# A change to a kernel

A Trainium2 kernel in raw Bass. Each change is traced through the code before it is run; then its result is given, and at the end why.

## The inputs

From the reference program:

~~~python
kernel_name = 'mk_gnn_resnorm_d1_gnn_r8_9aa351'
~~~

The reference program's inputs, by name, type and shape:

~~~text
x: float32 [4096, 512]
src: int32 [131072]
dst: int32 [131072]
edge_attr_8: float32 [131072, 8]
L0_gnn_Wq: float32 [512, 512]
L0_gnn_bq: float32 [512]
L0_gnn_Wk: float32 [512, 512]
L0_gnn_bk: float32 [512]
L0_gnn_Wv: float32 [512, 512]
L0_gnn_bv: float32 [512]
L0_gnn_Wo: float32 [512, 512]
L0_gnn_bo: float32 [512]
L0_gnn_ln1_g: float32 [512]
L0_gnn_ln1_b: float32 [512]
L0_gnn_ln2_g: float32 [512]
L0_gnn_ln2_b: float32 [512]
L0_gnn_W1: float32 [512, 1024]
L0_gnn_b1: float32 [1024]
L0_gnn_W2: float32 [1024, 512]
L0_gnn_b2: float32 [512]
~~~

## The kernel

This version passes the check below. Parts that the changes do not touch are left out, as marked.

~~~python
from contextlib import ExitStack
import concourse.bass as bass
from concourse import mybir
F32 = mybir.dt.float32
BF16 = mybir.dt.bfloat16
I32 = mybir.dt.int32
I16 = mybir.dt.int16
ALU = mybir.AluOpType
ACT = mybir.ActivationFunctionType
AX = mybir.AxisListType
P = 128
HEADS = 8
GROUP = 8
SUB = GROUP // 2
STREAMS = 8
SIDE = STREAMS // 2
REC = 12
LO = 64
EPS = 1e-5
PAIRS = GROUP // 2
PEEL = 5
RING = 3
FRONT = PEEL * GROUP
PAD_BIAS = -3.0e38
FLOOR = -1.0e38
TINY = 1.0e-30
HBUF = 4
RESET_AT = 240
SEED = float(0x5F3759DF - (1 << 31))
WHOLE = 12582912.0
NO_COL = 1 << 20
def layer_kernel(nc, x, src, dst, edge_bias, Wq, bq, Wk, bk, Wv, bv, Wo, bo, ln1_g, ln1_b,
                 ln2_g, ln2_b, W1, b1, W2, b2, out):
    L, C = x.shape
    E = src.shape[0]
    HID = W1.shape[1]
    D = C // HEADS
    NT = L // P
    KT = C // P
    HT = HID // P
    HI = L // LO
    COLS = E // P
    STEPS = COLS // STREAMS
    SPI = STEPS // NT
    TB = COLS // P
    RPP = L // P
    NAREA = (E // GROUP + 6 * L) // PEEL
    NBLK = NAREA * PEEL
    SH = SUB * HEADS
    FOLD = P // SH
    PADN = 80
    SCALE = float(D) ** -0.5
# ... lines 53 to 56 left out
    srcT = nc.dram_tensor("srcT", [COLS, P], I16, kind="Internal").ap()
    hiT = nc.dram_tensor("hiT", [COLS, P], I16, kind="Internal").ap()
    records = nc.dram_tensor("records", [NBLK * GROUP, REC], F32, kind="Internal").ap()
    row_info = nc.dram_tensor("row_info", [L, 4], F32, kind="Internal").ap()
    row_key = nc.dram_tensor("row_key", [L], F32, kind="Internal").ap()
    bias_rows = nc.dram_tensor("bias_rows", [3, 3 * C], BF16, kind="Internal").ap()
    q_rows = nc.dram_tensor("q_rows", [L, C], F32, kind="Internal").ap()
    x_rows = nc.dram_tensor("x_rows", [L, 2 * C], F32, kind="Internal").ap()
    kv = nc.dram_tensor("kv", [L, 2 * C], F32, kind="Internal").ap()
    blocks = records.rearrange("(n g) r -> n (g r)", g=GROUP)
    areas = records.rearrange("(n g) r -> n (g r)", g=FRONT)
    with ExitStack() as ctx:
        def sb(name, shape, dt=F32):
            return ctx.enter_context(nc.sbuf_tensor(name, shape, dt))
        def sem(name):
            return ctx.enter_context(nc.semaphore(name))
        HALF = GROUP * 2 * C
        region_a = sb("region_a", [P, RING * HALF])
        KV = [region_a[:, r * HALF:(r + 1) * HALF].rearrange("p (s c) -> p s c", s=GROUP) for r in range(RING)]
        pos_a = [0]
        def early(words):
            v = region_a[:, pos_a[0]:pos_a[0] + words]
            pos_a[0] += words
            return v
        edge_sb = early(COLS * HEADS)
        src_f, hi_f = (early(COLS) for _ in range(2))
        hi_b, lo_b = (early(COLS // 2).bitcast(BF16) for _ in range(2))
# ... lines 84 to 97 left out
        REGION_C = 17536
        region_c = sb("region_c", [P, REGION_C])
        pos_c = [0]
        def part(words):
            v = region_c[:, pos_c[0]:pos_c[0] + words]
            pos_c[0] += words
            return v
# ... lines 105 to 131 left out
        info_sb = part(RPP * 4).rearrange("p (j w) -> p j w", w=4)
        rec_w = [part(STREAMS * REC).rearrange("p (s r) -> p s r", s=STREAMS) for _ in range(2)]
        rank_w, base_w = part(STREAMS), part(STREAMS)
        used_sort = pos_c[0]
        pos_c[0] = 0
        row_q = part(2 * C)
        rec_all = part(4 * FRONT * REC).rearrange("p (s r) -> p s r", r=REC)
        x_w = part(2 * C)
        turned_in, turned_out = part(C), part(C)
        att, z2n = turned_in, turned_in
        attT, z2T = turned_out, part(C)
        s_all, z2 = part(2 * C), part(C)
        hT = part(HID)
        prods = part(GROUP * C).rearrange("p (s c) -> p s c", s=GROUP)
        vw = part(GROUP * C).rearrange("p (s c) -> p s c", s=GROUP)
        scT_sb, vT_sb = part(2 * P), part(C)
        assert max(used_sort, pos_c[0]) <= REGION_C
        pos_i = [sb(f"pos_i{i}", [P, STREAMS], I32) for i in range(2)]
        part_i = sb("part_i", [P, 1], I32)
        part_f = sb("part_f", [P, 1])
        side_i = sb("side_i", [P, 1], I32)
        side_f = sb("side_f", [P, 1])
        ones_bf = sb("ones_bf", [3, P], BF16)
        ident = sb("ident", [P, P])
        fold = sb("fold", [P, SH])
        quarter_f = sb("quarter_f", [P, 1])
        quarter_i = sb("quarter_i", [P, 1], I32)
        eps_t = sb("eps_t", [P, 1])
        offs = sb("offs", [HI, 1])
        ng_f = sb("ng_f", [NT, 1])
        ng_i = sb("ng_i", [NT, 1], I32)
# ... lines 163 to 181 left out
        cols = [sb(f"cols{r}", [P, GROUP], I32) for r in range(RING)]
        out_idx = sb("out_idx", [P, 1], I32)
        sc = sb("sc", [P, GROUP + 1, HEADS])
        pr = sb("pr", [P, GROUP + 2, HEADS])
        m_run = sb("m_run", [P, HEADS])
        l_run = sb("l_run", [P, HEADS])
        l_inv = sb("l_inv", [P, HEADS])
        singles = [ctx.enter_context(nc.psum_tensor(f"bank{i}", [P, 512], F32)) for i in range(4)]
        wide_ps = [ctx.enter_context(nc.psum_tensor(f"wide{b}", [P, 2, 512], F32)) for b in range(2)]
        bank = [singles[0], wide_ps[1][:, 0, :], singles[1], singles[2], singles[3], wide_ps[0][:, 0, :], wide_ps[0][:, 1, :], wide_ps[1][:, 1, :]]
        hist_ps = bank[3][0:HI, :]
        count_ps = bank[0][:, 0:SIDE * LO]
        turn_ps = bank[2]
        rows_ps = bank[0][:, SIDE * LO:SIDE * LO + NT * 4]
        qkv_ps = [bank[3], bank[4], bank[3]]
        scT_ps, sc_ps = bank[0][:, 0:2 * P], bank[0][:, 2 * P:2 * P + 2 * SH]
        vT_ps, acc_ps = bank[1], bank[7]
        wo_ps, q_ps = turn_ps, bank[3]
        h_ps = bank[5:7]
        y_ps, pv_ps = h_ps[0], bank[4][:, 0:(GROUP - 4) * HEADS].rearrange("p (s h) -> p s h", h=HEADS)
        names = """kv00 kv01 kv02 kv03 kv10 kv11 kv12 kv13 kv20 kv21 kv22 kv23 more_loaded rec_loaded src_loaded edges_loaded weights_loaded consts_a pad_ready
            table_cleared bias_cut bias_out bias_in hist_in hist_turned keys_ready turned turned_sb turned_out onehots_free onehots_ready hist_done prefix_in
            prefix_out info_ready info_out keys_loaded srcb0 srcb1 srcb_used hit_ready g_done sel_free oh1_ready
            counted1 table_ready pos_ready rec_ready scat0 scat1 x_loaded stats1 std1 z1_ready z1_turned z1_sb x_out
            qkv_done qkv_sb qkv_out place_ready placed rows_ready ng_turned ng_ready ng_out phase1_dve phase1_act
            phase1_pe weights2 q_loaded xb_ready xb_loaded cols_ready cols_free row_ready prods_a prods_b scT_ready
            scT_sb_ready sc_summed sc_ready p_ready v_pair0 v_pair1 v_pair2 v_pair3 summed0 summed1 summed2 summed3 landed0 landed1 landed2 landed3 vT_sb_ready acc_ready acc_taken
            att_ready att_turned
            att_sb wo_done z2_ready z2_turned z2_sb h_done0 h_done1 h_act0 h_act1 h_ready0 h_ready1 y_done y_taken out_ready out_sent consts_c
            s_ready quiet restarted pool_held dve_held sp_held""".split()
        S = {n: sem(n) for n in names}
        SRCB = [S["srcb0"], S["srcb1"]]
        SCAT = [S["scat0"], S["scat1"]]
        DMA_COUNTS = [S[f"kv{r}{pair}"] for r in range(RING) for pair in range(PAIRS)] + [S["more_loaded"]]
        H_ACT, H_READY = [S["h_act0"], S["h_act1"]], [S["h_ready0"], S["h_ready1"]]
        H_DONE = [S["h_done0"], S["h_done1"]]
        LANDED = [S[f"landed{pair}"] for pair in range(PAIRS)]
        V_READY = [S[f"v_pair{pair}"] for pair in range(PAIRS)]
        SUMMED = [S[f"summed{pair}"] for pair in range(PAIRS)]
        PRODS = [S["prods_a"], S["prods_b"]]
        KVS = [[S[f"kv{h}{pair}"] for pair in range(PAIRS)] for h in range(RING)]
        block = ctx.enter_context(nc.Block())
        def load_count(eng, t):
            return eng.value_load(counts[0:1, bass.ds(t, 1)], min_val=3, max_val=NBLK)
        def count_after(eng, t):
            return load_count(eng, eng.snap(nc.s_assert_within(t + 1, 1, NT, skip_runtime_bounds_check_because="t is a tile")))
        def tiles(eng):
            if eng.engine == mybir.EngineType.PE:
                return nc.Fori(0, NT, engines=[eng.engine], hint_back_edge=True)
            return nc.Fori(0, NT, engines=[eng.engine], head_slot={eng.engine: 0})
        def further(eng, n, body):
            with eng.If(n > 3):
                with nc.Fori(3, n, engines=[eng.engine], head_slot={eng.engine: 0} if eng.engine == mybir.EngineType.PE else None) as i:
                    body(i)
            eng.nop()
        @block.sync
        def _(sp):
# ... lines 239 to 277 left out
            def load_chunks(st, b):
                sp.wait_ge(S["srcb_used"], st + 1)
                sp.dma_start(srcb[b], chunk[bass.ds(st, 1), :].broadcast_to([P, STREAMS * P])).then_inc(SRCB[b], 16)
                for side in range(2):
                    of = slice(side * SIDE * P, (side + 1) * SIDE * P)
                    sp.dma_start(hib[b][side * HI:(side + 1) * HI, :], chunk_hi[bass.ds(st, 1), of].broadcast_to([HI, SIDE * P])).then_inc(SRCB[b], 16)
# ... lines 284 to 286 left out
            with tiles(sp) as it:
                sp.wait_ge(S["xb_ready"], it + 1)
                sp.dma_start(x_rows[bass.ts(it, P), :], xb_row).then_inc(S["x_out"], 16)
                for j in range(2, SPI):
# ... lines 291 to 302 left out
            with nc.allow_non_contiguous_dma(reason="one word a tile"):
                sp.wait_ge(S["ng_ready"], 1)
                sp.dma_start(counts[0:1, 0:NT], ng_i[:, :]).then_inc(S["ng_out"], 16)
            sp.wait_ge(S["phase1_pe"], 1)
            sp.wait_ge(S["phase1_dve"], 1)
            sp.dma_start(Wo_sb, Wo.rearrange("(k p) n -> p k n", p=P)).then_inc(S["weights2"], 16)
            sp.dma_start(W1_sb, W1.rearrange("(k p) n -> p k n", p=P)).then_inc(S["weights2"], 16)
            sp.dma_start(W2_sb, W2.rearrange("(k p) n -> p k n", p=P)).then_inc(S["weights2"], 16)
            sp.wait_ge(S["ng_out"], 16)
            ring, since, need, n_resets, count, coming = (
# ... lines 313 to 315 left out
            sp.sem_inc(S["cols_free"], 2)
            def arrived(r):
# ... lines 318 to 327 left out
                for pair in range(PAIRS):
                    sp.wait_ge(KVS[r][pair], sp.snap(need))
                    sp.sem_inc(LANDED[pair], 1)
                sp.sem_inc(S["cols_free"], 1)
# ... lines 332 to 346 left out
        def _(pool):
            def hold(semaphore, value):
                pool.wait_ge(semaphore, value)
                pool.sem_inc(S["pool_held"], 1)
            pool.iota(iota_i[:, :], pattern=[[1, P]], base=0, channel_multiplier=0).then_inc(S["consts_a"], 1)
            pool.iota(part_i[:, :], pattern=[[0, 1]], base=0, channel_multiplier=1).then_inc(S["consts_a"], 1)
            pool.iota(rid_i[:, :], pattern=[[1, LO]], base=0, channel_multiplier=LO).then_inc(S["consts_a"], 1)
            pool.memset(pad_rec[:, :, 0:HEADS], PAD_BIAS).then_inc(S["pad_ready"], 1)
            pool.memset(pad_rec[:, :, HEADS:HEADS + 1].bitcast(I32), NO_COL).then_inc(S["pad_ready"], 1)
            pool.memset(pad_rec[:, :, HEADS + 1:REC], 0.0).then_inc(S["pad_ready"], 1)
            pool.memset(rec_w[0][:, :, HEADS + 1:REC], 0.0).then_inc(S["consts_c"], 1)
            pool.memset(rec_w[1][:, :, HEADS + 1:REC], 0.0).then_inc(S["consts_c"], 1)
            pool.memset(region_a[:, used_early:], 0.0).then_inc(S["consts_c"], 1)
            pool.wait_ge(S["consts_c"], 3)
# ... lines 361 to 374 left out
            pool.wait_ge(S["ng_out"], 16)
            pool.wait_ge(S["phase1_pe"], 1)
            pool.wait_ge(S["rows_ready"], 1)
            names = "groups now ring side off page_left late pages since n_resets n_late n_row n_sent n_x count ahead left".split()
# ... lines 379 to 383 left out
            def take_rows(to, of):
                pool.tensor_copy(to, of).then_inc(S["row_ready"], 1)
                pool.reg_add(n_row, n_row, 1)
                hold(S["row_ready"], pool.snap(n_row))
            def load_tile(u):
                pool.indirect_dma_start(rec_all[:, u * FRONT:(u + 1) * FRONT, :].rearrange("p s r -> p (s r)"), None, areas,
                                        bass.IndirectOffsetOnAxis(ap=row_w[:, 1:2].bitcast(I32), axis=0)).then_inc(S["rec_loaded"], 16)
                pool.indirect_dma_start(row_q[:, u * C:(u + 1) * C], None, q_rows,
                                        bass.IndirectOffsetOnAxis(ap=row_w[:, 0:1].bitcast(I32), axis=0)).then_inc(S["q_loaded"], 16)
            def load_x(u):
                take_rows(row_x[:, :], tile_row(u)[:, 0:1])
                pool.indirect_dma_start(x_w, None, x_rows, bass.IndirectOffsetOnAxis(ap=row_x[:, 0:1], axis=0)).then_inc(S["xb_loaded"], 16)
            def send(u):
                pool.indirect_dma_start(out, bass.IndirectOffsetOnAxis(ap=out_idx[:, 0:1], axis=0), s_all[:, u * C:(u + 1) * C], None).then_inc(S["out_sent"], 16)
            def tile_row(u):
                return row_all[:, u, :].rearrange("p a w -> p (a w)").bitcast(I32)
            def late_page(t):
                take_rows(row_l[:, :].bitcast(I32), tile_row(bass.ds(t, 1)))
                with pool.If(pool.snap(pages) > 0):
                    pool.tensor_scalar(page[:, :], page[:, :], 1.0, None, ALU.add).then_inc(S["row_ready"], 1)
                with pool.Else():
                    pool.memset(page[:, :], 1.0).then_inc(S["row_ready"], 1)
                pool.reg_add(pages, pages, 1)
                pool.reg_add(n_row, n_row, 1)
                hold(S["row_ready"], pool.snap(n_row))
                pool.tensor_scalar(past[:, :], row_l[:, 2:3], page[:, 0:1], float(NAREA - 1), ALU.is_le, ALU.mult).then_inc(S["row_ready"], 1)
                pool.reg_add(n_row, n_row, 1)
                hold(S["row_ready"], pool.snap(n_row))
                pool.tensor_scalar(area_i[:, :], row_l[:, 1:2].bitcast(I32), page[:, 0:1], past[:, 0:1], ALU.add, ALU.max).then_inc(S["row_ready"], 1)
                pool.reg_add(n_row, n_row, 1)
                hold(S["row_ready"], pool.snap(n_row))
                pool.reg_add(n_late, n_late, 1)
                def load(at):
                    pool.indirect_dma_start(rec_all[:, at * FRONT:(at + 1) * FRONT, :].rearrange("p s r -> p (s r)"), None, areas,
                                            bass.IndirectOffsetOnAxis(ap=area_i[:, 0:1], axis=0)).then_inc(S["more_loaded"], 16)
# ... lines 419 to 426 left out
            def reset():
                with pool.If(pool.snap(since) >= RESET_AT):
                    pool.reg_add(n_resets, n_resets, 1)
                    hold(S["quiet"], pool.snap(n_resets))
                    pool.drain()
                    pool.dma_reset(range(DMA_COUNTS[0].num, DMA_COUNTS[-1].num + 1))
                    pool.sem_clear(range(DMA_COUNTS[0].num, DMA_COUNTS[-1].num + 1))
                    pool.reg_mov(n_late, 0)
                    pool.reg_mov(since, 0)
                    pool.drain().then_inc(S["restarted"], 1)
                pool.reg_add(since, since, 1)
            def take_cols(r, of):
                pool.tensor_copy(cols[r][:, :], rec_all[:, bass.ds(pool.snap(of, min_val=0, max_val=4 * FRONT - GROUP), GROUP), HEADS].bitcast(I32)
                                 ).then_inc(S["cols_ready"], 1)
            def gathers(r):
                if r == 0:
# ... lines 443 to 461 left out
            def tail_rows(t):
                with pool.If(t > 3):
                    pool.reg_add(n_sent, n_sent, 1)
                    hold(S["out_ready"], pool.snap(n_sent))
                    with pool.If(pool.snap(side) > 0):
                        send(1)
                    with pool.Else():
                        send(0)
                pool.nop()
            def tail_input(t):
                with pool.If(t > 1):
                    pool.reg_add(n_x, n_x, 1)
                    hold(S["s_ready"], pool.snap(n_x))
                    load_x(bass.ds(pool.snap(nc.s_assert_within(t - 2, 0, NT - 3, skip_runtime_bounds_check_because="the If has t > 1")), 1))
                pool.nop()
            def next_tile(t):
                with pool.If(t < NT - 1):
                    hold(S["q_loaded"], t * 16 + 16)
                    coming = pool.snap(nc.s_assert_within(t + 1, 1, NT - 1, skip_runtime_bounds_check_because="the If has t < NT - 1"))
                    take_rows(row_w[:, :].bitcast(I32), tile_row(bass.ds(coming, 1)))
                    with pool.If(pool.snap(side) > 0):
                        load_tile(0)
                    with pool.Else():
                        load_tile(1)
                    pool.reg_mov(count, load_count(pool, coming))
                pool.nop()
# ... lines 488 to 530 left out
        def _(act):
# ... lines 532 to 541 left out
            with tiles(act) as it:
                def table(j):
                    st = it * SPI + j
                    act.wait_ge(S["counted1"], st + 1)
                    act.wait_ge(S["g_done"], st)
                    act.copy(table_sb, count_ps).then_inc(S["table_ready"], 1)
                def fill(j):
                    st = it * SPI + j
                    act.wait_ge(SCAT[j % 2], (it * (SPI // 2) + j // 2) * 16 * STREAMS)
                    act.copy(rec_w[j % 2][:, :, 0:HEADS],
                             edge_sb[:, bass.ds(st * (STREAMS * HEADS), STREAMS * HEADS)].rearrange("p (s h) -> p s h", s=STREAMS)
                             )
                    act.copy(rec_w[j % 2][:, :, HEADS:HEADS + 1].rearrange("p s o -> p (s o)").bitcast(I32),
                             dst_i[:, bass.ds(st * STREAMS, STREAMS)]).then_inc(S["rec_ready"], 1)
                act.wait_ge(S["stats1"], it + 1)
                act.activation(std[:, :], mv[:, 1:2], ACT.Sqrt, bias=eps_t[:, :]).then_inc(S["std1"], 1)
                table(0)
                fill(0)
# ... lines 560 to 565 left out
                def keep(w):
                    act.wait_ge(S["qkv_done"], it * 3 + w + 1)
                    act.activation(rows[w], qkv_ps[w][:, :], ACT.Copy, scale=SCALE if w == 0 else 1.0).then_inc(S["qkv_sb"], 1)
# ... lines 569 to 590 left out
            def take_scT():
                act.wait_ge(S["scT_ready"], now)
                act.wait_ge(S["sc_summed"], groups)
                act.copy(scT_sb, scT_ps).then_inc(S["scT_sb_ready"], 1)
            def take_vT():
                act.wait_ge(SUMMED[3], now)
                act.wait_ge(S["acc_ready"], groups)
                act.copy(vT_sb, vT_ps[:, :]).then_inc(S["vT_sb_ready"], 1)
            def exponents():
                act.wait_ge(S["sc_ready"], now)
                act.activation(pv_ps, sc[:, 3:GROUP - 1, :], ACT.Exp)
                act.activation(pr[:, 0:GROUP + 1, :], sc[:, :, :], ACT.Exp).then_inc(S["p_ready"], 1)
                act.drain()
            def weigh(pair, reg, freed, t=None, first=False):
                v_part = region_a[:, bass.ds(act.snap(reg, min_val=0, max_val=(RING - 1) * HALF), HALF)].rearrange("p (s c) -> p s c", s=GROUP)
                act.wait_ge(SUMMED[pair], freed)
                for s in (2 * pair, 2 * pair + 1):
                    if s == 1:
                        if first:
                            with act.If(t > 0):
                                take_vT()
                        else:
                            take_vT()
                    for hd in range(HEADS):
                        of = slice(hd * D, (hd + 1) * D)
                        last = act.activation(vw[:, s, of], v_part[:, s, C + hd * D:C + (hd + 1) * D], ACT.Copy, scale=pr[:, s + 1, hd:hd + 1])
                last.then_inc(V_READY[pair], 1)
            def turn_att(k):
                act.wait_ge(S["att_turned"], k)
                act.copy(attT, turn_ps[:, :]).then_inc(S["att_sb"], 1)
            def turn_z2(k):
                act.wait_ge(S["z2_turned"], k + 1)
                for c in range(KT):
                    last = act.activation(z2T[:, c * P:(c + 1) * P], turn_ps[:, c * P:(c + 1) * P], ACT.Identity,
                                          bias=ln2_cols[:, 1, c:c + 1], scale=ln2_cols[:, 0, c:c + 1])
                last.then_inc(S["z2_sb"], 1)
            def hidden(k, a):
                if a == 0:
                    act.wait_ge(S["y_done"], k)
                act.wait_ge(H_DONE[a], k)
                for c in range(HT // 2):
                    ps = h_ps[a][:, c * P:(c + 1) * P]
                    half_b = b1_half[:, a * HT // 2 + c:a * HT // 2 + c + 1]
                    act.activation(hT[:, a * HID // 2 + c * P:a * HID // 2 + (c + 1) * P], ps, ACT.Identity, bias=half_b, scale=0.5)
                    last = act.activation(ps, ps, ACT.Tanh, bias=half_b, scale=0.5)
                last.then_inc(H_ACT[a], 1)
# ... lines 637 to 683 left out
        def _(dve):
            def hold(semaphore, value):
                dve.wait_ge(semaphore, value)
                dve.sem_inc(S["dve_held"], 1)
# ... lines 688 to 720 left out
            def one_hots(b, c0):
                dve.tensor_tensor(hi_oh[b][:, :, :], hi_b[:, bass.ds(c0, STREAMS)].unsqueeze(1).broadcast_to([P, HI, STREAMS]),
                                  bins[:, 0:HI, :], ALU.is_equal)
                return dve.tensor_tensor(lo_oh[b][:, :, :], lo_b[:, bass.ds(c0, STREAMS)].unsqueeze(1).broadcast_to([P, LO, STREAMS]),
                                         bins[:, :, :], ALU.is_equal)
# ... lines 726 to 783 left out
            def hits(b, n):
                dve.wait_ge(SRCB[b], n * 48)
                dve.tensor_scalar(hitT[b], hib[b], side_f[:, 0:1], None, ALU.is_equal).then_inc(S["hit_ready"], 1)
            hits(0, 1)
            with tiles(dve) as it:
                def step(j):
# ... lines 790 to 808 left out
                    dve.drain()
                    dve.tensor_reduce(base_w[:, :], sel.rearrange("p (s l) -> p s l", s=STREAMS), AX.X, ALU.add)
                    dve.drain()
                    dve.wait_ge(SCAT[b], (it * (SPI // 2) + j // 2) * 16 * STREAMS)
                    dve.tensor_tensor(pos_i[b][:, :], base_w[:, :], rank_w[:, :], ALU.add).then_inc(S["pos_ready"], 1)
                dve.wait_ge(S["x_loaded"], it * 16 + 16)
                dve.bn_stats(stats[:, :], x_in)
                dve.drain()
                dve.bn_aggr(mv[:, 0:2], stats[:, :]).then_inc(S["stats1"], 1)
                dve.wait_ge(S["x_out"], it * 16)
                dve.tensor_tensor(xb_row[:, 0:C], x_in, bo_all, ALU.add)
                dve.tensor_tensor(xb_row[:, C:2 * C], x_in, b2_all, ALU.add).then_inc(S["xb_ready"], 1)
                step(0)
                dve.wait_ge(S["std1"], it + 1)
# ... lines 823 to 826 left out
                step(1)
                dve.tensor_scalar(greater, keys_all, key_col[:, bass.ds(it, 1)], 0.0, ALU.is_gt, ALU.add, accum_out=rank_f)
                dve.drain()
                dve.tensor_scalar(rank_t, rank_f, 1.0 / P, 0.5 / P - 0.5, ALU.mult, ALU.add)
                dve.drain()
                dve.tensor_scalar(rank_t, rank_t, WHOLE, WHOLE, ALU.add, ALU.subtract)
                dve.drain()
                dve.scalar_tensor_tensor(rank_p, rank_t, -float(P), rank_f, ALU.mult, ALU.add)
                dve.drain()
                dve.wait_ge(S["placed"], it)
# ... lines 837 to 849 left out
            dve.memset(counts, 3)
            dve.tensor_reduce(ng_f[:, :], turn_ps[0:NT, 0:P], AX.X, ALU.max)
            dve.drain()
            dve.tensor_scalar(ng_i[:, :], ng_f[:, :], 3.0, None, ALU.max).then_inc(S["ng_ready"], 1)
            dve.drain().then_inc(S["phase1_dve"], 1)
            dve.wait_ge(S["ng_out"], 16)
            dve.wait_ge(S["qkv_out"], 32 * NT)
            groups, now, at, was, off, front, page_left, late, count, coming, q_at, older, oldest, sent, bias_at = (dve.alloc_register(f"dve_{n}") for n in (
                "groups", "now", "at", "was", "off", "front", "page_left", "late", "count", "coming", "q_at", "older", "oldest", "sent", "bias_at"))
            for r in (groups, at, was, off, front, late, q_at, older, oldest, sent):
                dve.reg_mov(r, 0)
            dve.reg_mov(now, 1)
            for sem_of in ("v_pair1", "v_pair2"):
                dve.sem_inc(S[sem_of], RING)
            dve.sem_inc(S["s_ready"], 1)
            dve.sem_inc(S["acc_taken"], 2)
            def slots(reg):
                return region_a[:, bass.ds(dve.snap(reg, min_val=0, max_val=(RING - 1) * HALF), HALF)].rearrange("p (s c) -> p s c", s=GROUP)
            def heads(ap):
                return ap.rearrange("p (h d) -> p h d", h=HEADS)
            def products():
                kv_in = slots(at)
                dve.wait_ge(S["scT_ready"], groups)
                for pair in range(PAIRS):
                    of = slice(2 * pair, 2 * pair + 2)
                    dve.wait_ge(LANDED[pair], now)
                    last = dve.tensor_tensor(prods[:, of, :], kv_in[:, of, 0:C],
                                             q_ps[:, :].unsqueeze(1).broadcast_to([P, 2, C]), ALU.mult)
                    if pair % 2:
                        last.then_inc(PRODS[pair // 2], 1)
            def weigh():
                kv_in = slots(was)
                dve.wait_ge(S["p_ready"], groups)
                for s in range(2, GROUP - 2, 2):
                    dve.wait_ge(SUMMED[s // 2], groups)
                    dve.tensor_tensor(vw[:, s:s + 2, :].rearrange("p s (h d) -> p s h d", h=HEADS),
                                      kv_in[:, s:s + 2, C:2 * C].rearrange("p s (h d) -> p s h d", h=HEADS),
                                      pv_ps[:, s - 2:s, :].unsqueeze(3).broadcast_to([P, 2, HEADS, D]),
                                      ALU.mult).then_inc(V_READY[s // 2], 1)
            def scale():
                dve.wait_ge(S["acc_ready"], groups)
                dve.tensor_tensor(heads(acc_ps[:, :]), heads(acc_ps[:, :]), pr[:, 0, :].unsqueeze(2).broadcast_to([P, HEADS, D]),
                                  ALU.mult).then_inc(S["acc_taken"], 1)
            def add_weights():
                dve.tensor_tensor(pr[:, GROUP + 1, :], l_run[:, :], pr[:, 0, :], ALU.mult)
                dve.drain()
                dve.tensor_reduce(l_run[:, :], pr[:, 1:GROUP + 2, :].rearrange("p s h -> p h s"), AX.X, ALU.add)
            def first_weights():
                dve.tensor_reduce(l_run[:, :], pr[:, 1:GROUP + 1, :].rearrange("p s h -> p h s"), AX.X, ALU.add)
            def finish(k):
                dve.tensor_scalar(l_inv[:, :], l_run[:, :], TINY, None, ALU.max)
                dve.drain()
                dve.reciprocal(l_inv[:, :], l_inv[:, :])
                dve.drain()
                dve.wait_ge(S["z2_turned"], k)
                dve.wait_ge(S["acc_ready"], groups)
                dve.tensor_tensor(heads(att), heads(acc_ps[:, :]), l_inv[:, :].unsqueeze(2).broadcast_to([P, HEADS, D]), ALU.mult).then_inc(S["att_ready"], 1)
                dve.drain().then_inc(S["acc_taken"], 1)
            def softmax(bias):
                dve.wait_ge(S["sc_summed"], groups)
                dve.tensor_tensor(sc[:, 1:GROUP + 1, :], sc_ps.rearrange("p (s h) -> p s h", s=GROUP), bias, ALU.add)
                dve.drain()
                dve.tensor_reduce(m_run[:, :], sc[:, :, :].rearrange("p s h -> p h s"), AX.X, ALU.max)
                dve.drain()
                dve.tensor_tensor(sc[:, :, :], sc[:, :, :], m_run[:, :].unsqueeze(1).broadcast_to([P, GROUP + 1, HEADS]),
                                  ALU.subtract).then_inc(S["sc_ready"], 1)
                dve.drain()
            def silu(k, a):
                of = slice(a * HID // 2, (a + 1) * HID // 2)
                dve.wait_ge(H_ACT[a], k)
                dve.scalar_tensor_tensor(hT[:, of], h_ps[a][:, :], 1.0, hT[:, of], ALU.add, ALU.mult).then_inc(H_READY[a], 1)
            def summed(reg):
                return s_all[:, bass.ds(dve.snap(reg, min_val=0, max_val=C), C)]
            def take_y(k, s_w):
                dve.wait_ge(S["y_done"], k + 1)
                dve.tensor_tensor(s_w, s_w, y_ps[:, :], ALU.add).then_inc(S["y_taken"], 1)
                dve.drain()
            def last_norm(u, s_w):
                dve.bn_stats(stats[:, :], s_w)
                dve.drain()
                dve.bn_aggr(mv[:, 2:4], stats[:, :])
                dve.drain()
                inverse_root(1)
                dve.tensor_copy(out_idx[:, :], row_all[:, u, 0].bitcast(I32))
                dve.tensor_scalar(s_w, s_w, mv[:, 2:3], rstd[:, 1:2], ALU.subtract, ALU.mult)
                dve.drain().then_inc(S["out_ready"], 1)
            def inverse_root(of):
                dve.tensor_scalar(var_w[:, :], mv[:, 2 * of + 1:2 * of + 2], EPS, None, ALU.add)
                dve.drain()
                dve.tensor_scalar(root[:, :].bitcast(I32), var_w[:, :].bitcast(I32), -0.5, SEED, ALU.mult, ALU.add)
                for three in (3.0, 12.0, 768.0):
                    dve.drain()
                    dve.scalar_tensor_tensor(root_t[:, :], root[:, :], var_w[:, 0:1], root[:, :], ALU.mult, ALU.mult)
                    dve.drain()
                    dve.scalar_tensor_tensor(root[:, :], root_t[:, :], -three, root[:, :], ALU.add, ALU.mult)
                dve.drain()
                dve.tensor_scalar(rstd[:, of:of + 1], root[:, :], 2.0 ** -13, None, ALU.mult)
                dve.drain()
            def middle(k):
                dve.wait_ge(S["xb_loaded"], k * 16)
                dve.wait_ge(S["wo_done"], k)
                dve.tensor_tensor(z2, wo_ps[:, :], x_w[:, 0:C], ALU.add)
                dve.drain()
                dve.bn_stats(stats[:, :], z2)
                dve.drain()
                dve.bn_aggr(mv[:, 0:2], stats[:, :])
                dve.drain()
                inverse_root(0)
                dve.tensor_scalar(z2n, z2, mv[:, 0:1], rstd[:, 0:1], ALU.subtract, ALU.mult).then_inc(S["z2_ready"], 1)
            def residual(s_w):
                dve.tensor_tensor(s_w, z2, x_w[:, C:2 * C], ALU.add).then_inc(S["s_ready"], 1)
                dve.drain()
            def body(t, stage):
                if stage == 0:
                    hold(S["q_loaded"], t * 16 + 16)
                    dve.tensor_copy(q_ps[:, :], row_q[:, bass.ds(dve.snap(q_at, min_val=0, max_val=C), C)])
                    dve.drain()
                products()
                if stage == 0:
                    with dve.If(t > 0):
                        weigh()
                        scale()
                        add_weights()
                        dve.drain()
                    with dve.If(t > 2):
                        dve.reg_add(oldest, oldest, 1)
                        silu(dve.snap(oldest), 1)
                    dve.memset(sc[:, 0, :], FLOOR)
                else:
                    weigh()
                    dve.tensor_copy(sc[:, 0, :], m_run[:, :])
                if stage == 1:
                    with dve.If(t > 2):
                        take_y(dve.snap(oldest), summed(dve.snap(dve.snap(q_at) * -1 + C)))
                    with dve.If(t > 0):
                        finish(t)
                    first_weights()
                    dve.drain()
                if stage == 2:
                    scale()
                    add_weights()
                    with dve.If(t > 1):
                        silu(dve.snap(older), 0)
                    dve.drain()
# ... lines 994 to 997 left out
                dve.reg_add(groups, groups, 1)
                dve.reg_add(now, now, 1)
                dve.reg_mov(was, at)
                dve.reg_mov(at, dve.snap(dve.snap(dve.snap(at) + HALF) % (RING * HALF)))
                if stage == 2:
                    dve.reg_mov(coming, count_after(dve, t))
                if stage < 3:
                    page_in = rec_all[:, bass.ds(dve.snap(front, min_val=0, max_val=FRONT), FRONT), 0:HEADS]
                    softmax(page_in[:, stage * GROUP:(stage + 1) * GROUP, :])
                else:
# ... lines 1008 to 1010 left out
                    with dve.If(dve.snap(page_left) < 1):
                        dve.reg_mov(off, dve.snap(dve.snap(late) + 2 * FRONT))
                        dve.reg_mov(late, dve.snap(dve.snap(late) * -1 + FRONT))
                        dve.reg_mov(page_left, PEEL)
                    softmax(rec_all[:, bass.ds(dve.snap(bias_at, min_val=0, max_val=4 * FRONT - GROUP), GROUP), 0:HEADS])
                if stage == 0:
                    with dve.If(t > 1):
# ... lines 1018 to 1045 left out
            def half(u):
                return s_all[:, (u % 2) * C:(u % 2 + 1) * C]
# ... lines 1048 to 1068 left out
        def _(pe):
# ... lines 1070 to 1075 left out
            pe.wait_ge(S["turned_sb"], 2)
            pe.matmul(count_ps, zeros_bf[:, 0:P], zeros_bf[:, 0:SIDE * LO], start=True, stop=True)
            pe.sem_inc(S["onehots_free"], HBUF)
            pe.sem_inc(S["srcb_used"], 2)
            def count(b):
                for s in range(SIDE):
                    for side in range(2):
                        last = pe.matmul(count_ps[side * HI:(side + 1) * HI, s * LO:(s + 1) * LO], hi_oh[b][:, :, side * SIDE + s],
                                         lo_oh[b][:, :, side * SIDE + s], start=False, stop=True, skip_group_check=True)
                return last
            with pe.Fori(0, STEPS // HBUF) as i:
# ... lines 1087 to 1092 left out
            for side in range(2):
                last = pe.matmul(hist_ps[:, side * SIDE * LO:(side + 1) * SIDE * LO], ident[:, side * HI:(side + 1) * HI], hist_f,
                                 start=True, stop=True)
            last.then_inc(S["hist_turned"], 1)
            pe.wait_ge(S["prefix_in"], 1)
            pe.matmul(turn_ps[0:HI, 0:1], triT[0:HI, 0:HI], offs[:, :], start=True, stop=True).then_inc(S["prefix_out"], 1)
            pe.wait_ge(S["info_ready"], 1)
            pe.matmul(bank[0][:, 0:SIDE * LO + NT * 4], zeros_bf[:, 0:P], zeros_bf[:, 0:SIDE * LO + NT * 4], start=True, stop=True)
            for side, of in enumerate((ident, shifted)):
                last = pe.matmul(count_ps, of[0:HI, :], start_tab[:, side * SIDE:(side + 1) * SIDE, :].rearrange("h s l -> h (s l)"),
                                 start=False, stop=True, skip_group_check=True)
            last.then_inc(S["counted1"], 1)
            pe.wait_ge(S["weights_loaded"], 16 * 13)
            pe.wait_ge(S["bias_in"], 16)
            pe.sem_inc(S["sel_free"], 1)
            with tiles(pe) as it:
                def place():
                    pe.wait_ge(S["place_ready"], it + 1)
                    pe.matmul(rows_ps, place_oh, tile_info[:, :, :].rearrange("p t w -> p (t w)"), start=False, stop=True,
                              skip_group_check=True).then_inc(S["placed"], 1)
                def step(j):
                    st = it * SPI + j
# ... lines 1115 to 1118 left out
                    for s in range(SIDE):
                        for side in range(2):
                            rows = slice(side * HI, (side + 1) * HI)
                            last = pe.matmul(wide_ps[b][:, side, s * LO:(s + 1) * LO], hitT[b][rows, s * P:(s + 1) * P],
                                             table_sb[rows, s * LO:(s + 1) * LO], start=True, stop=True)
                    last.then_inc(S["g_done"], 1)
                    pe.wait_ge(S["oh1_ready"], st + 1)
# ... lines 1126 to 1128 left out
                def project(w):
                    pe.wait_ge(S["qkv_sb"], it * 3 + w // 2)
                    pe.matmul(qkv_ps[w][:, :], ones_bf[:, :], bias_bf[:, w * C:(w + 1) * C], start=True, stop=False)
                    for c in range(KT):
                        last = pe.matmul(qkv_ps[w][:, :], zT1[:, c * P:(c + 1) * P], Wqkv[:, w, c, :],
                                         start=False, stop=c == KT - 1)
                    last.then_inc(S["qkv_done"], 1)
                step(0)
                pe.wait_ge(S["z1_ready"], it + 1)
                for c in range(KT):
                    last = pe.transpose(turn_ps[:, c * P:(c + 1) * P], z1[:, c * P:(c + 1) * P], ident[:, :])
                last.then_inc(S["z1_turned"], 1)
                for j in range(1, SPI):
# ... lines 1142 to 1148 left out
            pe.wait_ge(S["z1_sb"], NT)
            pe.transpose(turn_ps[0:NT, 0:P], widest, ident[:, :]).then_inc(S["ng_turned"], 1)
            pe.wait_ge(S["qkv_done"], 3 * NT)
            pe.sem_inc(S["phase1_pe"], 1)
            pe.wait_ge(S["qkv_sb"], 3 * NT)
            pe.wait_ge(S["sel_free"], STEPS + 1)
            pe.wait_ge(S["ng_out"], 16)
            groups, now, ahead, count, coming, older, oldest = (pe.alloc_register(f"pe_{n}") for n in ("groups", "now", "ahead", "count", "coming", "older", "oldest"))
            pe.reg_mov(older, 0)
            pe.reg_mov(oldest, 0)
            pe.reg_mov(groups, 0)
            pe.reg_mov(now, 1)
            pe.reg_mov(ahead, RING)
            for sem_of in ("y_taken", "y_done", "z2_turned", "acc_ready", "summed0", "summed1", "summed2", "summed3"):
                pe.sem_inc(S[sem_of], 1)
            prod_cols = prods.rearrange("p s (h j i) -> p i (s h) j", h=HEADS, j=FOLD)
            def sum_d(a):
                if a == 0:
                    pe.wait_ge(S["scT_sb_ready"], groups)
                    pe.wait_ge(S["sc_ready"], groups)
                pe.wait_ge(PRODS[a], now)
                for i in range(D // FOLD):
                    last = pe.matmul(scT_ps[:, a * P:(a + 1) * P], prod_cols[:, i, a * SH:(a + 1) * SH], ident[:, :],
                                     start=i == 0, stop=i == D // FOLD - 1, is_transpose=True)
                if a == 1:
                    last.then_inc(S["scT_ready"], 1)
            def turn_scores():
                pe.wait_ge(S["scT_sb_ready"], now)
                for a in range(2):
                    last = pe.matmul(sc_ps[:, a * SH:(a + 1) * SH], scT_sb[:, a * P:(a + 1) * P], fold[:, :], start=True, stop=True)
                last.then_inc(S["sc_summed"], 1)
            def sum_v(pair):
                if pair == 0:
                    pe.wait_ge(S["vT_sb_ready"], groups)
                pe.wait_ge(V_READY[pair], ahead)
                for s in (2 * pair, 2 * pair + 1):
                    for c in range(KT):
                        last = pe.matmul(vT_ps[:, c * P:(c + 1) * P], vw[:, s, c * P:(c + 1) * P], ident[:, :],
                                         start=s == 0 and c == 0, stop=s == GROUP - 1, is_transpose=True,
                                         skip_group_check=True)
                last.then_inc(SUMMED[pair], 1)
            def turn_sum(first=False):
                pe.wait_ge(S["vT_sb_ready"], groups)
                pe.wait_ge(S["acc_taken"], groups)
                for c in range(KT):
                    last = pe.matmul(acc_ps[:, c * P:(c + 1) * P], vT_sb[:, c * P:(c + 1) * P], ident[:, :],
                                     start=first and c == 0, stop=c == KT - 1, is_transpose=True, skip_group_check=True)
                last.then_inc(S["acc_ready"], 1)
            def turn_att(k):
                pe.wait_ge(S["att_ready"], k)
                for c in range(KT):
                    last = pe.transpose(turn_ps[:, c * P:(c + 1) * P], att[:, c * P:(c + 1) * P], ident[:, :])
                last.then_inc(S["att_turned"], 1)
            def out_proj(k):
                pe.wait_ge(S["weights2"], 48)
                pe.wait_ge(S["att_sb"], k)
                for c in range(KT):
                    last = pe.matmul(wo_ps[:, :], attT[:, c * P:(c + 1) * P], Wo_sb[:, c, :], start=c == 0, stop=c == KT - 1)
                last.then_inc(S["wo_done"], 1)
            def turn_z2(k):
                pe.wait_ge(S["z2_ready"], k)
                for c in range(KT):
                    last = pe.transpose(turn_ps[:, c * P:(c + 1) * P], z2n[:, c * P:(c + 1) * P], ident[:, :])
                last.then_inc(S["z2_turned"], 1)
            def up(k, a):
                if a == 0:
                    pe.wait_ge(S["z2_sb"], k)
                    pe.wait_ge(S["y_taken"], k)
                for m in range(a * HT // 2, (a + 1) * HT // 2):
                    for c in range(KT):
                        last = pe.matmul(h_ps[m // 4][:, (m % 4) * P:(m % 4 + 1) * P], W1_sb[:, c, m * P:(m + 1) * P],
                                         z2T[:, c * P:(c + 1) * P], start=c == 0, stop=c == KT - 1)
                last.then_inc(H_DONE[a], 1)
            def down(k, a):
                pe.wait_ge(H_READY[a], k)
                for m in range(a * HT // 2, (a + 1) * HT // 2):
                    last = pe.matmul(y_ps[:, :], hT[:, m * P:(m + 1) * P], W2_sb[:, m, :], start=m == 0, stop=m == HT - 1)
                if a == 1:
                    last.then_inc(S["y_done"], 1)
            def body(t, stage):
                if stage == 1:
                    with pe.If(t > 1):
                        pe.reg_add(older, older, 1)
                        turn_z2(pe.snap(older))
                    pe.nop()
                sum_d(0)
                if stage == 0:
                    with pe.If(t > 0):
                        turn_sum()
                    sum_d(1)
                    turn_scores()
                    with pe.If(t > 0):
                        sum_v(0)
                        sum_v(1)
                        sum_v(2)
                        sum_v(3)
                        with pe.If(t > 2):
                            pe.reg_add(oldest, oldest, 1)
                            down(pe.snap(oldest), 0)
                    with pe.If(t > 2):
                        down(pe.snap(oldest), 1)
                    pe.nop()
                else:
                    if stage == 1:
                        with pe.If(t > 0):
                            turn_sum()
                    else:
                        turn_sum(stage == 2)
                    sum_d(1)
                    turn_scores()
                    sum_v(0)
                    sum_v(1)
                    if stage == 2:
                        pe.reg_mov(coming, count_after(pe, t))
                    sum_v(2)
                    sum_v(3)
                if stage == 1:
                    with pe.If(t > 1):
                        up(pe.snap(older), 0)
                if stage == 2:
                    with pe.If(t > 1):
                        up(pe.snap(older), 1)
                if stage == 1:
                    with pe.If(t > 0):
                        turn_att(t)
                if stage == 2:
                    with pe.If(t > 0):
                        out_proj(t)
                for r in (groups, now, ahead):
                    pe.reg_add(r, r, 1)
            pe.reg_mov(coming, load_count(pe, 0))
# ... lines 1280 to 1284 left out
            turn_sum()
            for pair in range(PAIRS):
                sum_v(pair)
            for r in (groups, now):
                pe.reg_add(r, r, 1)
            turn_sum()
# ... lines 1291 to 1304 left out
_INS = ["x", "src", "dst", "edge_attr_8"] + ["L0_gnn_" + n for n in (
    "Wq", "bq", "Wk", "bk", "Wv", "bv", "Wo", "bo", "ln1_g", "ln1_b", "ln2_g", "ln2_b", "W1", "b1", "W2", "b2")]
def kernel(**inputs):
# ... lines 1308 to 1313 left out
    for name in _INS:
        a = _np.ascontiguousarray(inputs[name])
        arrays[f"in_{name}_dram"] = a
        args.append(nc.dram_tensor(f"in_{name}_dram", a.shape, _mybir.dt.from_np(a.dtype), kind="ExternalInput").ap())
    shape = inputs["x"].shape
    args.append(nc.dram_tensor("out_0_dram", shape, _mybir.dt.float32, kind="ExternalOutput").ap())
# ... lines 1320 to 1323 left out
~~~

## The check

Each version is built for the chip and then run in the instruction-level simulator with its race detector on. The run must end, and the outputs must be finite and agree with the reference within bounds. A version can fail by a data race, a semaphore race, a deadlock, NaN or inf, wrong values, a read of memory that it has not written, or a refusal by the build. The simulator fills memory that was never written with NaN and refuses most reads of bytes that still belong to an earlier tile. The race detector takes semaphore waits and drains, with what follows from them, as order. Queue order serves between TensorE's matmuls and transposes, except in the row-tile case below; on another engine it does not order a compute instruction's write after an earlier compute instruction's read, whatever the distance. It also counts as data races, when nothing orders them, two engines on one PSUM bank and 32-partition quadrant, reads included; two matmuls from different row tiles of one tiling mode into one bank and quadrant; and two Pool instructions in which different Q7 cores both read or both write the same 16 partitions, the cores being counted from each operand's start partition. A wait on an engine's compute instruction covers its earlier compute instructions. Most reads of SBUF or PSUM bytes last written under another tensor's name are refused, padding included.

## Change 1, to the kernel above

~~~diff
--- before.py
+++ after.py
@@ -144,7 +144,7 @@
         hT = part(HID)
         prods = part(GROUP * C).rearrange("p (s c) -> p s c", s=GROUP)
         vw = part(GROUP * C).rearrange("p (s c) -> p s c", s=GROUP)
-        scT_sb, vT_sb = part(2 * P), part(C)
+        scT_sb, vT_sb = part(P), part(C)
         assert max(used_sort, pos_c[0]) <= REGION_C
         pos_i = [sb(f"pos_i{i}", [P, STREAMS], I32) for i in range(2)]
         part_i = sb("part_i", [P, 1], I32)
@@ -194,7 +194,7 @@
         turn_ps = bank[2]
         rows_ps = bank[0][:, SIDE * LO:SIDE * LO + NT * 4]
         qkv_ps = [bank[3], bank[4], bank[3]]
-        scT_ps, sc_ps = bank[0][:, 0:2 * P], bank[0][:, 2 * P:2 * P + 2 * SH]
+        scT_ps, sc_ps = bank[0][:, 0:P], bank[0][:, P:P + SH]
         vT_ps, acc_ps = bank[1], bank[7]
         wo_ps, q_ps = turn_ps, bank[3]
         h_ps = bank[5:7]
@@ -204,7 +204,7 @@
             prefix_out info_ready info_out keys_loaded srcb0 srcb1 srcb_used hit_ready g_done sel_free oh1_ready
             counted1 table_ready pos_ready rec_ready scat0 scat1 x_loaded stats1 std1 z1_ready z1_turned z1_sb x_out
             qkv_done qkv_sb qkv_out place_ready placed rows_ready ng_turned ng_ready ng_out phase1_dve phase1_act
-            phase1_pe weights2 q_loaded xb_ready xb_loaded cols_ready cols_free row_ready prods_a prods_b scT_ready
+            phase1_pe weights2 q_loaded xb_ready xb_loaded cols_ready cols_free row_ready prods_ready scT_ready
             scT_sb_ready sc_summed sc_ready p_ready v_pair0 v_pair1 v_pair2 v_pair3 summed0 summed1 summed2 summed3 landed0 landed1 landed2 landed3 vT_sb_ready acc_ready acc_taken
             att_ready att_turned
             att_sb wo_done z2_ready z2_turned z2_sb h_done0 h_done1 h_act0 h_act1 h_ready0 h_ready1 y_done y_taken out_ready out_sent consts_c
@@ -218,7 +218,6 @@
         LANDED = [S[f"landed{pair}"] for pair in range(PAIRS)]
         V_READY = [S[f"v_pair{pair}"] for pair in range(PAIRS)]
         SUMMED = [S[f"summed{pair}"] for pair in range(PAIRS)]
-        PRODS = [S["prods_a"], S["prods_b"]]
         KVS = [[S[f"kv{h}{pair}"] for pair in range(PAIRS)] for h in range(RING)]
         block = ctx.enter_context(nc.Block())
         def load_count(eng, t):
@@ -875,8 +874,8 @@
                     dve.wait_ge(LANDED[pair], now)
                     last = dve.tensor_tensor(prods[:, of, :], kv_in[:, of, 0:C],
                                              q_ps[:, :].unsqueeze(1).broadcast_to([P, 2, C]), ALU.mult)
-                    if pair % 2:
-                        last.then_inc(PRODS[pair // 2], 1)
+                    if pair == 1:
+                        last.then_inc(S["prods_ready"], 1)
             def weigh():
                 kv_in = slots(was)
                 dve.wait_ge(S["p_ready"], groups)
@@ -906,8 +905,12 @@
                 dve.tensor_tensor(heads(att), heads(acc_ps[:, :]), l_inv[:, :].unsqueeze(2).broadcast_to([P, HEADS, D]), ALU.mult).then_inc(S["att_ready"], 1)
                 dve.drain().then_inc(S["acc_taken"], 1)
             def softmax(bias):
+                far = sc[:, SUB + 1:, :]
+                dve.tensor_reduce(far, prods[:, SUB:, :].rearrange("p s (h d) -> p s h d", h=HEADS), AX.X, ALU.add)
+                dve.drain()
+                dve.tensor_tensor(far, far, bias[:, SUB:, :], ALU.add)
                 dve.wait_ge(S["sc_summed"], groups)
-                dve.tensor_tensor(sc[:, 1:GROUP + 1, :], sc_ps.rearrange("p (s h) -> p s h", s=GROUP), bias, ALU.add)
+                dve.tensor_tensor(sc[:, 1:SUB + 1, :], sc_ps.rearrange("p (s h) -> p s h", s=SUB), bias[:, 0:SUB, :], ALU.add)
                 dve.drain()
                 dve.tensor_reduce(m_run[:, :], sc[:, :, :].rearrange("p s h -> p h s"), AX.X, ALU.max)
                 dve.drain()
@@ -975,6 +978,7 @@
                         dve.reg_add(oldest, oldest, 1)
                         silu(dve.snap(oldest), 1)
                     dve.memset(sc[:, 0, :], FLOOR)
+                    dve.drain()
                 else:
                     weigh()
                     dve.tensor_copy(sc[:, 0, :], m_run[:, :])
@@ -1161,22 +1165,17 @@
             pe.reg_mov(ahead, RING)
             for sem_of in ("y_taken", "y_done", "z2_turned", "acc_ready", "summed0", "summed1", "summed2", "summed3"):
                 pe.sem_inc(S[sem_of], 1)
-            prod_cols = prods.rearrange("p s (h j i) -> p i (s h) j", h=HEADS, j=FOLD)
-            def sum_d(a):
-                if a == 0:
-                    pe.wait_ge(S["scT_sb_ready"], groups)
-                    pe.wait_ge(S["sc_ready"], groups)
-                pe.wait_ge(PRODS[a], now)
+            prod_cols = prods[:, 0:SUB, :].rearrange("p s (h j i) -> p i (s h) j", h=HEADS, j=FOLD)
+            def sum_d():
+                pe.wait_ge(S["scT_sb_ready"], groups)
+                pe.wait_ge(S["sc_ready"], groups)
+                pe.wait_ge(S["prods_ready"], now)
                 for i in range(D // FOLD):
-                    last = pe.matmul(scT_ps[:, a * P:(a + 1) * P], prod_cols[:, i, a * SH:(a + 1) * SH], ident[:, :],
-                                     start=i == 0, stop=i == D // FOLD - 1, is_transpose=True)
-                if a == 1:
-                    last.then_inc(S["scT_ready"], 1)
+                    last = pe.matmul(scT_ps, prod_cols[:, i, :], ident[:, :], start=i == 0, stop=i == D // FOLD - 1, is_transpose=True)
+                last.then_inc(S["scT_ready"], 1)
             def turn_scores():
                 pe.wait_ge(S["scT_sb_ready"], now)
-                for a in range(2):
-                    last = pe.matmul(sc_ps[:, a * SH:(a + 1) * SH], scT_sb[:, a * P:(a + 1) * P], fold[:, :], start=True, stop=True)
-                last.then_inc(S["sc_summed"], 1)
+                pe.matmul(sc_ps, scT_sb, fold[:, :], start=True, stop=True).then_inc(S["sc_summed"], 1)
             def sum_v(pair):
                 if pair == 0:
                     pe.wait_ge(S["vT_sb_ready"], groups)
@@ -1231,11 +1230,10 @@
                         pe.reg_add(older, older, 1)
                         turn_z2(pe.snap(older))
                     pe.nop()
-                sum_d(0)
+                sum_d()
                 if stage == 0:
                     with pe.If(t > 0):
                         turn_sum()
-                    sum_d(1)
                     turn_scores()
                     with pe.If(t > 0):
                         sum_v(0)
@@ -1254,7 +1252,6 @@
                             turn_sum()
                     else:
                         turn_sum(stage == 2)
-                    sum_d(1)
                     turn_scores()
                     sum_v(0)
                     sum_v(1)
~~~

### Trace

1. The diff in order.
- `scT_sb` shrinks from 2P to P words, so `vT_sb` moves down by 128 words in `region_c`.
- `scT_ps` and `sc_ps` become columns 0:128 and 128:160 of bank 0.
- The names `prods_a` and `prods_b` and the list `PRODS` go, and `prods_ready` comes.
- `products()` increments once, at pair 1.
- `softmax` gains a `tensor_reduce` of `prods[:, SUB:]` into `sc[:, 5:9]`, a drain and an in-place bias add. The PSUM add now covers `sc[:, 1:5]`.
- `body` stage 0 on the Vector engine gains a drain after the memset.
- On TensorE, `sum_d` becomes one chain over slots 0..3, `turn_scores` becomes one matmul, and both `sum_d(1)` calls go.

2. Shapes. SUB = 4 and HEADS = 8, so SH = 32 and FOLD = 4. `prods[:, 0:SUB, :].rearrange("p s (h j i) -> p i (s h) j")` merges s (step C) with h (step D, 8·D = C), as the old view did. `prod_cols[:, i, :]` is [P, 32, 4], which is 128 stationary columns against the 128-column `ident`. The output `scT_ps` is [128, 128]. `turn_scores` takes `scT_sb` [128, 128] and `fold` [128, 32] and gives [128, 32], which matches `sc_ps` = P:P+SH. `act.copy(scT_sb, scT_ps)` is 128 to 128. All shapes agree.

3. Is slot-to-score indexing right? Slot s belongs in `sc[:, s+1]`. Slots 0..3 go to 1..4 through `sc_ps` with `bias[:, 0:SUB]`. Slots 4..7 go to 5..8 through `far` with `bias[:, SUB:]`. The reduce input is [P, 4, 8, D] and its output is [P, 4, 8]. It sums all D products of one head, the same sum that the transpose chain plus `fold` made. The reduce has three free dims, everything is fp32, and it reads SBUF only. Values match.

4. Accumulation bits in bank 0. The chain starts with `start=i == 0` and ends before `turn_scores` issues its own `start=True`. The Trainium skill on PSUM says `first_mm` clears bits and not data, so the `scT_ps` data is unharmed, and nothing accumulates onto it later. The next group's chain starts afresh. One group at a time is open in this bank.

5. Bank 0 between engines. TensorE writes `scT_ps` for group g after `sc_ready >= groups` and `scT_sb_ready >= groups`, so both the Vector read of `sc_ps` and the ScalarE read of `scT_ps` for g-1 are done. Values at trip 0 are 0 and 0, which pass with no reader of an earlier group. At trip 5 both waits ask 5, met by group 4. ScalarE reads after `scT_ready >= now`. TensorE writes `sc_ps` after `scT_sb_ready >= now`, and Vector reads after `sc_summed`. The two waits now stand in the single `sum_d`, ahead of every write to bank 0. No collision.

6. `prods` near half. Vector writes pairs 0 and 1, and the increment on pair 1 covers pair 0. TensorE waits `prods_ready >= now`: 1 on the first trip, 6 on the sixth. Before rewriting, `products()` waits `scT_ready >= groups`, posted by the last chain matmul. Pairs 2 and 3 start at word 4·C, disjoint from the 0..4·C that TensorE reads meanwhile.

7. `prods` far half, written and read on the Vector engine. The Trainium skill's Vector page warns that the pipeline flush does not make a same-engine read after write safe, so each stage needs a covering wait or an explicit drain between `products()` and the reduce.
- Stage 0, t = 0: both `If` bodies are skipped, and the added `dve.drain()` after the memset closes it.
- Stage 0, t > 0: the drain in `add_weights` and the added one close it.
- Stage 1: `dve.drain()` follows `first_weights()`.
- Stage 2: `dve.drain()` follows the `If`.
- Stage 3: lines 994 to 997 are left out. `l_run` must be updated per group, and the `add_weights` helper carries a drain, but the call is not printed for this stage. This stays unseen.

8. The write after read on the far half: the reduce reads, then `dve.drain()` follows at once, then the next `products()` writes. Closed.

9. Is `sc` free when `far` is written, now earlier than the `sc_summed` wait? ScalarE reads `sc` of g-1 in two activations, and the increment on the second, `p_ready`, covers the first. Vector waits `p_ready >= groups` in `weigh()`, before softmax(g) in every stage, and inside `If(t > 0)` at stage 0. At t = 0, stage 0, no earlier group exists. The Vector's own subtraction of g-1 is followed by `dve.drain()`. So the earlier write is ordered without `sc_summed`.

10. Inside `softmax`: reduce, drain, then `far` is read and rewritten, then `sc[:, 1:5]` is written, drain, then the max reduce reads all nine rows. Row 0 comes from the memset or `tensor_copy`, ahead of those drains. All bytes are written and ordered.

11. Does the bias read lose an order, since `bias[:, SUB:]` is read before `sc_summed`? `take_cols` reads the same group's records on Pool before the row gathers, those gathers raise the KV semaphores, and SP posts `LANDED[pair]` after `wait_ge(KVS[r][pair], ...)`. Vector has waited on all four `LANDED` at `now` in `products()`. The record wait on Pool is left out, but that chain did not run through TensorE.

12. `scT_ready` now means only pairs 0 and 1 are multiplied. Could a KV slot or `q_ps` be overwritten early? The slot also holds V, which is read only after `exponents`, behind `sc_ready`. Vector posts `sc_ready` after all four products. A slot released once its V is weighed is therefore safe for K too. The release wait itself is in `gathers`, left out. `q_ps` is rewritten by Vector itself after softmax drains.

13. ScalarE reading V of pairs 2 and 3 formerly also had `PRODS[1]` through TensorE. It still waits `sc_ready >= now`, and Vector passed `LANDED[2]` and `LANDED[3]` before that. Closed.

14. Deadlock. TensorE's first wait per group is now `prods_ready`, which needs only `LANDED[0..1]` and `scT_ready >= groups`. Nothing Vector does in `products()` depends on this group's `turn_sum`. The order `sum_d`, `turn_sum`, `turn_scores`, `sum_v` keeps the rest, and one `scT_ready` and one `sc_summed` per group remain. No cycle.

15. Layout. Growth is negative, so the assert holds. `vT_sb` now begins on words that `scT_sb` used to fill. ScalarE writes both, `scT_sb` first, after the phase change. The name is still `region_c`. The kv and `more_loaded` names keep their places in `names`, so the range cleared in `reset()` is unchanged.

16. Weighing up. No printed line yields a fault. The riskiest new access is the reduce's read of `prods[:, SUB:]`. It is closed by the added stage-0 drain and by the drains of stages 1 and 2, with stage 3 resting on left-out lines. The forecast is that the version passes.

Verdict before the run: it passes the check (chance of passing: 86 in 100).

### Result

The version passed the check. It also gave the right result on a Trainium2 chip.

## Why change 1 passed

A near version failed with a data race:

~~~text
RaceCondition: Single-core race (core 0)
READ(region_c) without proper synchronization with prior op WRITE(region_c) which is DVE instruction #2498, but this READ is only synchronized with DVE instructions through #2495.
Prior Instruction I-2747 : DVE TensorTensor out=[dt.float32@region_c_set+10112:[[17536, 128], [1, 1024]]] in=[dt.float32@region_a_set:R[DVE_tmp_2752][[24576, 128], [1024, 2], [1, 512]], dt.float32@bank2_set:[[512, 128], [0, 2], [1, 512]]] op=AluOpType.mult 
Current Instruction I-2813 : DVE TensorReduce out=[dt.float32@bank0_set+160:[[512, 128], [1, 32]]] in=[dt.float32@region_c_set+10112:[[17536, 128], [64, 32], [1, 64]]] op=AluOpType.add axis=AxisListType.X 
~~~

From that version to this one:

~~~diff
--- before.py
+++ after.py
@@ -195,5 +195,5 @@
         rows_ps = bank[0][:, SIDE * LO:SIDE * LO + NT * 4]
         qkv_ps = [bank[3], bank[4], bank[3]]
-        scT_ps, sc_ps = bank[0][:, 0:P], bank[0][:, P:P + 2 * SH]
+        scT_ps, sc_ps = bank[0][:, 0:P], bank[0][:, P:P + SH]
         vT_ps, acc_ps = bank[1], bank[7]
         wo_ps, q_ps = turn_ps, bank[3]
@@ -906,8 +906,10 @@
                 dve.drain().then_inc(S["acc_taken"], 1)
             def softmax(bias):
-                dve.tensor_reduce(sc_ps[:, SH:], prods[:, SUB:, :].rearrange("p s (h d) -> p (s h) d", h=HEADS), AX.X, ALU.add)
-                dve.drain()
+                far = sc[:, SUB + 1:, :]
+                dve.tensor_reduce(far, prods[:, SUB:, :].rearrange("p s (h d) -> p s h d", h=HEADS), AX.X, ALU.add)
+                dve.drain()
+                dve.tensor_tensor(far, far, bias[:, SUB:, :], ALU.add)
                 dve.wait_ge(S["sc_summed"], groups)
-                dve.tensor_tensor(sc[:, 1:GROUP + 1, :], sc_ps.rearrange("p (s h) -> p s h", s=GROUP), bias, ALU.add)
+                dve.tensor_tensor(sc[:, 1:SUB + 1, :], sc_ps.rearrange("p (s h) -> p s h", s=SUB), bias[:, 0:SUB, :], ALU.add)
                 dve.drain()
                 dve.tensor_reduce(m_run[:, :], sc[:, :, :].rearrange("p s h -> p h s"), AX.X, ALU.max)
@@ -977,4 +979,5 @@
                         silu(dve.snap(oldest), 1)
                     dve.memset(sc[:, 0, :], FLOOR)
+                    dve.drain()
                 else:
                     weigh()
@@ -1173,5 +1176,5 @@
             def turn_scores():
                 pe.wait_ge(S["scT_sb_ready"], now)
-                pe.matmul(sc_ps[:, 0:SH], scT_sb, fold[:, :], start=True, stop=True).then_inc(S["sc_summed"], 1)
+                pe.matmul(sc_ps, scT_sb, fold[:, :], start=True, stop=True).then_inc(S["sc_summed"], 1)
             def sum_v(pair):
                 if pair == 0:
~~~

The riskiest place is the new Vector read of `prods[:, SUB:, :]` in `softmax`, which reads what `products()` wrote on the same engine. Between them at stage 0 with t = 0 both `dve.If` bodies are skipped, so the drain in `add_weights()` and the one after it do not run. Only the added `dve.drain()` after `dve.memset(sc[:, 0, :], FLOOR)` remains, before the reduce.

The near version lacks that line. Its message names the multiply into `region_c` at 10112, [1, 1024], which is pair 2 (two slots of 512), and the reduce that starts at 10112, ordered only through #2495 when the write is #2498. The message names no stage. Stage 0 at t = 0 is the likely one, since stages 1 and 2 print their own drains and stage 3's printed path is the same in both versions.

The rule is in the check's text: waits and drains give order. The Trainium skill's Vector page agrees that the pipeline flush makes no same-engine read after write safe.

The near version also put the reduce's output into bank 0 before `dve.wait_ge(S["sc_summed"], groups)`, where TensorE may be writing. This version writes `sc` in SBUF. That bank hazard was not run to a message.

The trace in hindsight. The forecast was right. Step 7 decided it: it names stage 0 at t = 0 and the added drain. Step 14 is false twice. "TensorE's first wait per group is now `prods_ready`": `sum_d()` waits `scT_sb_ready` and `sc_ready` first, and stage 1 with t > 1 waits in `turn_z2` before that. "needs only `LANDED[0..1]` and `scT_ready >= groups`": stage 0 also holds on `q_loaded`. The pass settles that no deadlock follows. Step 13 is wrong about pair 2: the Vector engine's `weigh()` runs over slots 2 to 5 and posts `V_READY[1]` and `V_READY[2]`, so the V of pair 2 is read by the Vector engine, which has itself waited on `LANDED[2]`. Steps 7 (stage 3), 11 and 12 rested on left-out lines, and step 13 on the unprinted order of ScalarE's calls; the pass settles these for the simulator.

To carry over. When a reduction moves from TensorE onto the Vector engine that wrote its input, trace every branch between write and read, with each `If` skipped, for a drain or wait that always runs.
